# A change to a kernel

A Trainium2 kernel in raw Bass for eight cores. Each change is traced through the code before it is run; then its result is given, and at the end why.

## The inputs

From the reference program:

~~~python
kernel_name = 'mk_prb_d2_jaxref_r8_d1d3a8'
~~~

The reference program's inputs, by name, type and shape, before any split over the cores:

~~~text
L0_attn_x: float32 [4, 1024, 128]
L0_attn_WQ: float32 [128, 128]
L0_attn_WK: float32 [128, 128]
L0_attn_WO: float32 [128, 128]
L0_attn_Winv: float32 [128, 128]
L0_attn_U_b: float32 [128, 64]
L0_attn_V_b: float32 [128, 64]
L0_attn_W_b: float32 [128, 64]
L0_attn_bias_b: float32 [128]
L0_attn_U_t: float32 [128, 64]
L0_attn_V_t: float32 [128, 64]
L0_attn_W_t: float32 [128, 64]
L0_attn_X_t: float32 [128, 64]
L0_attn_bias_t: float32 [128]
L0_attn_alpha_bi: float32 []
L0_attn_alpha_tri: float32 []
L0_ffn_W1: float32 [8, 128, 512]
L0_ffn_b1: float32 [8, 512]
L0_ffn_W2: float32 [8, 256, 128]
L0_ffn_b2: float32 [8, 128]
L0_ffn_Wr: float32 [128, 8]
L0_ffn_br: float32 [8]
L1_attn_c_attn_w: float32 [128, 384]
L1_attn_c_attn_b: float32 [384]
L1_attn_c_proj_w: float32 [128, 128]
L1_attn_c_proj_b: float32 [128]
L1_ffn_w_freq_real: float32 [128, 128]
L1_ffn_w_freq_imag: float32 [128, 128]
L1_ffn_bias: float32 [128]
~~~

## The kernel

This version passes the check below. Parts that the changes do not touch are left out, as marked.

~~~python
from contextlib import ExitStack
import numpy as np
import concourse.bass as bass
from concourse import mybir
F32 = mybir.dt.float32
F32R = mybir.dt.float32r
ALU = mybir.AluOpType
ACT = mybir.ActivationFunctionType
AX = mybir.AxisListType
B, T, D, R = 4, 1024, 128, 64
E, HF = 8, 256
NH, HD = 16, 8
ST = 4
MASK = -10000.0
FAR = -1.0e38
EPS = 1e-5
N_CORES = 8
HALVES = N_CORES // B
P = 128
OWN = T // HALVES
NO = OWN // P
NG = OWN // ST
NTL = NO + 1
TOK = NTL * P
# ... lines 25 to 33 left out
KW = 2 * NG + P
HG = 4
GH = NH // HG
# ... lines 37 to 43 stand in the diff
PACK1 = dict(wrep=2 * NH * 32, wv=D, wf=2 * D, dft=3 * D, cproj=D, bqk=2 * HG, bv=D)
def columns(pack):
    at, out = 0, {}
# ... lines 47 to 50 left out
class Chain:
    def __init__(self, eng, sem):
        self.eng, self.sem, self.n = eng, sem, 0
    def __call__(self, ins):
        self.n += 1
        ins.then_inc(self.sem, 1)
        self.eng.wait_ge(self.sem, self.n)
# ... lines 58 to 76 stand in the diff
GAP_STEPS = [("V", 0, 0), ("K", 1, 0), ("K", 1, 1), ("K", 2, 0)]
def late_steps():
# ... lines 79 to 106 stand in the diff
DVE_PIECE = PIECE[0, 2]
def fill_banks():
# ... lines 109 to 120 stand in the diff
class Walk:
    def run(self, do, steps):
        for step in steps:
            self.step = step
            do(self, *step)
    def fills(self):
        return FILL_OF[self.step]
    def misc(self):
        return FILLS[self.fills()][0]
    def of_bank(self):
        return FILLS[self.fills()][1]
    def piece(self):
        return PIECE[self.step[1:]]
def build(nc, a, out):
    with ExitStack() as ctx:
        def sb(name, shape, dt=F32):
            return ctx.enter_context(nc.sbuf_tensor(name, shape, dt))
        def sem(name):
            return ctx.enter_context(nc.semaphore(name))
        banks = ctx.enter_context(nc.psum_tensor("banks", [P, 8, 512], F32))
        bank = [banks[:, i, :] for i in range(8)]
# ... lines 142 to 146 left out
        e_ = {k: early[:, v] for k, v in early_at.items()}
        w = {k: pack0[:, v] for k, v in pack0_at.items()}
        w1 = {k: pack1[:, v] for k, v in pack1_at.items()}
        ident = e_["ident"]
# ... lines 151 to 155 left out
        xst, gsum = sb("xst", [P, NX, D]), sb("gsum", [P, 3, D])
        ones = sb("ones", [P, 512])
        xnT, z, zs = sb("xnT", [P, TOK]), sb("z", [P, TOK]), sb("zs", [P, TOK])
# ... lines 159 to 165 stand in the diff
        L, Lh, Ll = sb("L", [P, 6 * R]), sb("Lh", [P, 7 * R], F32R), sb("Ll", [P, 7 * R], F32R)
        zh, zl = sb("zh", [P, TOK], F32R), sb("zl", [P, TOK], F32R)
        woT, bb = sb("woT", [P, D]), sb("bb", [P, 2])
# ... lines 169 to 175 left out
        identr = sb("identr", [P, P], F32R)
# ... lines 177 to 179 left out
        wrep = w1["wrep"].rearrange("p (k h e) -> p k h e", k=2, h=NH)
        bqs, bl, lowq = sb("bqs", [P, HG]), sb("bl", [P, 2, HG]), sb("lowq", [P, 1])
        aT, G = sb("aT", [P, 2, D]), sb("G", [P, D])
# ... lines 183 to 216 stand in the diff
        scan_ready, z_ready = sem("scan_ready"), sem("z_ready")
        zh_ready, zl_ready, Ll_ready = sem("zh_ready"), sem("zl_ready"), sem("Ll_ready")
        set1_ps, set1_sb, set2_ps, set2_sb = sem("set1_ps"), sem("set1_sb"), sem("set2_ps"), sem("set2_sb")
        bb_ready, g_ps, g_sb = sem("bb_ready"), sem("g_ps"), sem("g_sb")
        lg_ps, dif_ready, tanh_ready, w9_ready = sem("lg_ps"), sem("dif_ready"), sem("tanh_ready"), sem("w9_ready")
        w9_ps, w9T_ready, lg_used = sem("w9_ps"), sem("w9T_ready"), sem("lg_used")
        r_ps, r_act, r_dve = sem("r_ps"), sem("r_act"), sem("r_dve")
        w1h_ready, w1l_ready, w1l1_ready = sem("w1h_ready"), sem("w1l_ready"), sem("w1l1_ready")
        h_ps, sil_ready, h_used = sem("h_ps"), sem("sil_ready"), sem("h_used")
        y_ps, y_used = sem("y_ps"), sem("y_used")
        xn2_ready, xn2_ps, xn2T_ready, xn2l_ready = sem("xn2_ready"), sem("xn2_ps"), sem("xn2T_ready"), sem("xn2l_ready")
# ... lines 228 to 235 stand in the diff
        oT_ready, f_ps, out_ready, out_done = sem("oT_ready"), sem("f_ps"), sem("out_ready"), sem("out_done")
        block = ctx.enter_context(nc.Block())
        cols = [slice(lo * P, hi * P) for lo, hi in CHUNKS]
# ... lines 239 to 241 left out
        def strided(lo, hi):
            return slice(TOK + lo // ST, TOK + min(hi, OWN) // ST)
        def every(lo, hi):
# ... lines 245 to 252 stand in the diff
        def pair(p):
            return slice(p * PW, (p + 1) * PW)
        def misc_full(eng, wk):
            eng.wait_ge(m_ps, wk.fills() + 1)
        @block.sync
        def _(sp):
            sp.dma_start(x[:, LN1[0], :], a["x"][:, LN1[0], :]).then_inc(x_in, 16)
            sp.dma_start(x[:, LN1[1], :], a["x"][:, LN1[1], :]).then_inc(xo_in, 16)
            for e in range(E):
                sp.dma_start(experts[:, e, :], a["experts"][e]).then_inc(expert_in[e], 16)
                if e == 1:
                    sp.dma_start(pack0[:, 0:B1], a["pack0"][:, 0:B1]).then_inc(pack0_in, 16)
# ... lines 265 to 290 stand in the diff
            sp.wait_ge(out_done, 2 * 16)
        @block.scalar
        def _(act):
# ... lines 294 to 313 left out
            def layer1(wk, kind, g, i):
                if kind == "K":
                    misc_full(act, wk)
                    side, lo, hi = PIECES[g][i]
                    piece, n = wk.piece(), hi - lo
                    if piece >= SLOTS:
                        act.wait_ge(*converted(piece - SLOTS))
                    act.wait_ge(identr_ready, 4)
                    o = bank[wk.misc()][:, 0:n]
                    if piece == DVE_PIECE:
                        pass
                    elif side == "Q":
                        S.activation(kt[piece % SLOTS][:, 0:n], o, ACT.Identity, scale=SCALE, bias=bqs[:, g:g + 1])
                    else:
                        S.activation(kt[piece % SLOTS][:, 0:n], o, ACT.Identity, bias=w1["bqk"][:, HG + g:HG + g + 1])
                    k = "QK".index(side)
                    S.activation(hp[piece % SLOTS][:, 0:n], o, ACT.Identity, scale=(lowq[:, :], e_["low"][:, 1:2])[k],
                                 bias=bl[:, k, g:g + 1]).then_inc(hp_ready if piece == DVE_PIECE else m_used[wk.misc()], 1)
                elif kind == "V":
                    misc_full(act, wk)
                    at = 0
                    act.wait_ge(twice_ready, 2)
                    for lo, hi in V_SLOTS[i]:
                        n = (hi - lo) * D
                        last = S.activation(vaug[:, lo:hi, :, 0:HD], bank[wk.misc()][:, at:at + n]
                                            .rearrange("p (j h e) -> p j h e", h=NH, e=HD), ACT.Identity,
# ... lines 340 to 363 stand in the diff
            xh_out(0)
            high(1)
            xT_out(0)
# ... lines 367 to 375 left out
            def others():
                act.wait_ge(ln_ready, 2)
                for t in range(NTL, NX):
                    S.activation(xst[:, t, :], x[:, t, :], ACT.Identity, scale=ln[:, 5, t:t + 1],
                                 bias=ln[:, 6, t:t + 1]).then_inc(xno_ready, 1)
# ... lines 381 to 401 left out
            for c in range(2):
                n = width[c]
                for e in range(E):
# ... lines 405 to 438 left out
                    if c == 0 and e == E - 1:
# ... lines 440 to 442 left out
                        S.activation(mloc_r[:, :], mloc[:, :], ACT.Copy).then_inc(identr_ready, 1)
                        S.activation(lowq[:, :], e_["low"][:, 0:1], ACT.Copy, scale=SCALE)
                        S.activation(bl[:, 1, :], w1["bqk"][:, HG:2 * HG], ACT.Identity, scale=e_["low"][:, 1:2])
                        S.activation(bqs[:, :], w1["bqk"][:, 0:HG], ACT.Copy, scale=SCALE).then_inc(identr_ready, 1)
                        act.wait_ge(identr_ready, 3)
# ... lines 448 to 457 stand in the diff
                        xn2T_out(0)
                        act.wait_ge(shift_ps, 1)
                        S.activation(shift[:, :], bank[7][:, 0:D], ACT.Copy).then_inc(shift_sb, 1)
# ... lines 461 to 465 left out
            S.activation(aT[:, :, :], bank[0][:, 0:2 * D].rearrange("p (k n) -> p k n", k=2), ACT.Copy,
                         scale=1.0 / D).then_inc(g_sb, 1)
# ... lines 468 to 474 left out
        def _(pool):
            G_ = nc.gpsimd
            link = Chain(pool, g_chain)
            link(G_.memset(power[:, :], -0.5))
# ... lines 479 to 485 stand in the diff
            def low(e):
                pool.wait_ge(w1h_ready, e + 1)
                G_.tensor_tensor(W1l[e], experts[:, e, 0:2 * HF], W1h[e].bitcast(F32),
                                 ALU.subtract).then_inc(w1l_ready, 1)
# ... lines 490 to 503 left out
            def z_low(c):
                pool.wait_ge(zh_ready, c + 1)
                G_.tensor_tensor(zl[:, cols[c]], z[:, cols[c]], zh[:, cols[c]].bitcast(F32), ALU.subtract).then_inc(zl_ready, 1)
            z_low(0)
            low(5)
            low(6)
            z_low(1)
# ... lines 511 to 524 stand in the diff
                                      base=0, pattern=[[1, P]], channel_multiplier=-1))
                for lo, other in ((0, 64), (64, 0)):
                    last = G_.memset(mloc[lo:lo + 64, other:other + 64], FAR)
                link(last)
# ... lines 529 to 539 stand in the diff
                pool.wait_ge(twice_ready, 2)
                link(G_.tensor_copy(vaug[:, 2:, :, HD], twice[:, 1:2].unsqueeze(2).broadcast_to([P, NO, NH])))
                pool.sem_inc(mask_ready, 1)
# ... lines 543 to 552 stand in the diff
                                      fill=MASK, base=0, pattern=[[0, NO], [-1, P]], channel_multiplier=1))
                for lo, other in ((0, 64), (64, 0)):
                    last = G_.memset(mask1[lo:lo + 64, :, 2 * NG + other:2 * NG + other + 64], FAR)
# ... lines 556 to 564 left out
            masks_global()
            masks_local()
# ... lines 567 to 586 stand in the diff
                    G_.tensor_tensor(x[:, 0:NO, :], x[:, 0:NO, :], shift[:, :].unsqueeze(1).broadcast_to([P, NO, D]),
                                     ALU.add).then_inc(shifted, 1)
# ... lines 589 to 601 stand in the diff
            link = Chain(dve, d_chain)
            V = nc.vector
# ... lines 604 to 773 left out
            def layer1(wk, kind, g, i):
                if kind == "K" and wk.piece() == DVE_PIECE:
# ... lines 776 to 791 stand in the diff
                    misc_full(dve, wk)
                    V.tensor_tensor(x[:, lo:hi, :], x[:, lo:hi, :],
                                    bank[wk.misc()][:, 0:(hi - lo) * D].rearrange("p (t d) -> p t d", d=D),
                                    ALU.add).then_inc(m_used[wk.misc()], 1)
                elif kind == "A":
                    tile, n = 2 * (g % PAIRS) + i // 2, 4 * g + i
# ... lines 798 to 810 stand in the diff
                    top4 = mx[:, g % 2, :, :]
                    hi, lo = nm[:, g % 2, :, :, KQ], nm[:, g % 2, :, :, KQ + 1]
                    dve.wait_ge(a_used, 2 * GH * (g + 1))
                    V.tensor_scalar(hi, top4, -1.0, None, ALU.mult).then_inc(n_hi, 1)
                    dve.wait_ge(n_hi, g + 1)
                    V.scalar_tensor_tensor(out=lo, in0=top4, scalar=-1.0, in1=hi.bitcast(F32),
                                           op0=ALU.mult, op1=ALU.subtract).then_inc(n_ready, 1)
# ... lines 818 to 831 stand in the diff
                    heads, p = g // PAIRS, g % PAIRS
# ... lines 833 to 845 stand in the diff
            link(statistics2(1, *CHUNKS[1]))
            variance(slice(*CHUNKS[1]))
# ... lines 848 to 852 left out
        def _(pe):
            def mm(o, l, r_, first=True, last=True, **k):
                return pe.matmul(o, l, r_, start=first, stop=last, **k)
# ... lines 856 to 928 left out
            def layer1(wk, kind, g, i):
# ... lines 930 to 937 left out
                if kind == "K":
                    side, lo, hi = PIECES[g][i]
# ... lines 940 to 947 left out
                elif kind == "V":
                    pe.wait_ge(xn2T_ready, i + 1)
                    rows = [xn2T[:, s] for s in tiles]
                    rows = rows[0:3] if i == 0 else [rows[3], xn2T[:, ST - 1:OWN:ST], xn2T[:, OWN:TOK]]
                    for k, row in enumerate(rows):
                        last = mm(o[:, tiles[k]], row, w1["wv"])
                    last.then_inc(m_ps, 1)
                    values.append((m_used[wk.misc()], wk.of_bank() + 1))
# ... lines 956 to 1037 stand in the diff
                        pe.wait_ge(g_sb, 2)
                    pe.wait_ge(xn2T_ready, i + 1)
                    for t in range(lo, hi):
# ... lines 1041 to 1047 stand in the diff
                    turned[g] = (m_used[wk.misc()], wk.of_bank() + 1)
                elif kind == "F":
# ... lines 1050 to 1062 stand in the diff
                for e in range(E):
                    hidden(c, e)
                    if c == 0 and e == 0:
# ... lines 1066 to 1111 left out
                    if e or c:
                        down(*((c, e - 1) if e else (0, E - 1)))
                    if c == 1 and e == 0:
# ... lines 1115 to 1122 stand in the diff
                        mm(bank[7][:, 0:D], bvT[:, :], w1["cproj"], False, True).then_inc(shift_ps, 1)
                    if c == 1 and e == LN2_AT:
                        transposes2(0)
# ... lines 1126 to 1148 left out
    own = 1.0 / (half * OWN + np.arange(1, OWN + 1))
    other = 1.0 / ((1 - half) * OWN + ST * np.arange(1, NG + 1))
# ... lines 1151 to 1166 left out
    sp = {n[7:]: v for n, v in a.items() if n.startswith("L1_ffn_")}
    def rows(v, n=1):
# ... lines 1169 to 1189 left out
    for core in range(N_CORES):
        b, half = divmod(core, HALVES)
        made = constants(half)
        own, other = (l0["x"][b, h * OWN:(h + 1) * OWN] for h in (half, 1 - half))
        other = other.reshape(NG, ST, D)
        tiles = np.concatenate([own.reshape(NO, P, D).transpose(1, 0, 2), other[:, ST - 1:], other[:, :ST - 1]], 1)
# ... lines 1196 to 1207 left out
    for core in range(N_CORES):
        b, half = divmod(core, HALVES)
        y[b, half * OWN:(half + 1) * OWN] = got.results[core]["out_dram"].transpose(1, 0, 2).reshape(OWN, D)
    return y
~~~

## The check

Each version is built for the chip and then run in the instruction-level simulator with its race detector on. The run must end, and the outputs must be finite and agree with the reference within bounds. A version can fail by a data race, a semaphore race, a deadlock, NaN or inf, wrong values, a read of memory that it has not written, or a refusal by the build. The simulator fills memory that was never written with NaN and refuses most reads of bytes that still belong to an earlier tile.

## Change 1, to the kernel above

~~~diff
--- before.py
+++ after.py
@@ -37,7 +37,9 @@
 KQ = 3 * HD
 KM = KQ + 2
 KC = TOK + NG
-PARTS = ("local", "own", "other")
+KO = 26
+KB = 28
+PARTS = ("own", "other", "local")
 EARLY = dict(ident=P, Wr=E, br=E, desc=E, flag=1, nflag=1, otherm=1, low=2)
 PACK0 = dict(Winv=D, WO=D, WQ=D, WK=D, vb=3 * R, wb=3 * R, ub=2 * R, ut=R, xt=R, bias_b=1, bias_t=1, al_bi=1,
              al_tri=1, al_rows=1, b1=2 * HF // P * E)
@@ -58,19 +60,17 @@
 PAIRS = NO // 2
 UNITS = HG * PAIRS
 PW = 2 * P
-SETS = 2 * len(PARTS)
 MID = CHUNKS[0][1] * P
 PIECES = [[("Q", 0, MID), ("K", 0, MID), ("K", MID, TOK), ("Q", MID, OWN)],
           [("Q", 0, MID), ("K", 0, MID), ("K", MID, TOK), ("Q", MID, OWN)],
          [("Q", 0, MID), ("K", 0, MID), ("K", MID, TOK), ("Q", MID, OWN)],
          [("K", 0, OWN), ("K", OWN, TOK), ("Q", 0, OWN)]]
-KZ = 3
-MISC = "VYKMTU"
+MISC = "VYKMU"
 MB = 6
 LEAD_MB = (6, 7, 6, 7, 4, 5, 6, 7, 4, 5, 4, 7, 5, 6, 4)
-AB = ((0, 1), (2, 3))
-SB = (4, 5)
-END_SB = (1, 3, 4, 5)
+AB = (0, 1, 2)
+SB = (3, 4, 5)
+FB = (0, 1)
 OB = 7
 V_SLOTS = (((2, 5),), ((5, 6), (0, 2)))
 EARLY_STEPS = [("K", 0, 0), ("K", 0, 1)]
@@ -79,28 +79,24 @@
     steps = [("K", 0, 2), ("V", 0, 1), ("A", 0, 0), ("A", 0, 1), ("K", 0, 3), ("A", 0, 2), ("K", 1, 2), ("A", 0, 3),
              ("K", 1, 3), ("N", 0, 0), ("A", 1, 0), ("K", 2, 1), ("Y", 0, 0), ("M", 0, 0), ("A", 1, 1), ("K", 2, 3)]
     ends = [("K", 2, 2), ("K", 3, 0), ("K", 3, 1), ("K", 3, 2), ("Y", 0, 1)]
-    for u in range(UNITS - 1):
+    for u in range(UNITS):
         more = u + 1 < UNITS
+        steps += [("G", u, 0)]
         steps += [("A", u + 1, 2)] * more
-        steps += [("S", u, 0)]
+        steps += [("G", u, 1)]
         steps += [("A", u + 1, 3)] * more
-        steps += [("S", u, 1)]
         if u:
             steps += [("P", u - 1, i) for i in range(len(PARTS))] + [("O", u - 1, 0)]
-        steps += [("S", u, 2)]
+        steps += [("B", u, 0), ("L", u, 0)]
         steps += [("N", u + 1, 0), ("M", u + 1, 0)] * more
-        steps += [("S", u, 3)]
         steps += [("T", u - 1, 0)] * (u > 0)
-        steps += [("S", u, 4)]
+        steps += [("B", u, 1), ("L", u, 1)]
         if u + 2 < UNITS:
-            steps += [("A", u + 2, 0), ("S", u, 5), ("A", u + 2, 1)]
-        else:
-            steps += [("S", u, 5)]
+            steps += [("A", u + 2, 0), ("A", u + 2, 1)]
         steps += ends[u:u + 1]
     u = UNITS - 1
-    return steps + [("S", u, 0), ("S", u, 1)] + [("P", u - 1, i) for i in range(len(PARTS))] + \
-        [("O", u - 1, 0), ("S", u, 2), ("S", u, 3), ("T", u - 1, 0), ("P", u, 0), ("S", u, 4), ("S", u, 5), ("P", u, 1),
-         ("U", 0, 0), ("P", u, 2), ("F", 0, 0), ("O", u, 0), ("T", u, 0), ("U", 1, 0), ("F", 1, 0)]
+    return steps + [("U", 0, 0), ("P", u, 0), ("P", u, 1), ("F", 0, 0), ("P", u, 2), ("O", u, 0), ("T", u, 0), ("U", 1, 0),
+                    ("F", 1, 0)]
 STEPS = late_steps()
 ALL_STEPS = EARLY_STEPS + GAP_STEPS + STEPS
 PIECE = {step[1:]: n for n, step in enumerate(s for s in ALL_STEPS if s[0] == "K")}
@@ -109,12 +105,10 @@
     steps = sum(kind in MISC for kind, _, _ in ALL_STEPS)
     order = LEAD_MB + (MB,) * (steps - len(LEAD_MB))
     return [(b, order[:n].count(b)) for n, b in enumerate(order)]
-def score_bank(n):
-    k = n - UNITS * SETS + 2 * len(END_SB)
-    if k < 0:
-        return SB[n % len(SB)], n - len(SB)
-    return END_SB[k % len(END_SB)], n - len(END_SB) if k >= len(END_SB) - len(SB) else None
+def score_fills():
+    return {step: 2 * k for k, step in enumerate(s for s in STEPS if s[0] in "GL")}
 FILLS = fill_banks()
+SCORES = score_fills()
 FILL_OF = {step: n for n, step in enumerate(s for s in ALL_STEPS if s[0] in MISC)}
 FILLS_OF = {b: sum(f[0] == b for f in FILLS) for b in (4, 5, 6, 7)}
 SLOTS = 4
@@ -159,7 +153,7 @@
         carry = sb("carry", [P, 2])
         xh, xl = sb("xh", [P, TOK], F32R), sb("xl", [P, TOK], F32R)
         W1s = sb("W1s", [P, 2 * E, 2 * HF], F32R)
-        KE = GH * KC // (2 * HF)
+        KE = 6
         W1h, W1l = ([W1s[:, (k * KE + e) if e < KE else 2 * KE + k * (E - KE) + e - KE, :] for e in range(E)]
                     for k in range(2))
         UB, UTb = sb("UB", [P, D]), sb("UTb", [R + E + 1, D])
@@ -183,34 +177,34 @@
         mask1 = sb("mask1", [P, NO, KW])
         mloc, mloc_r = sb("mloc", [P, P]), sb("mloc_r", [P, P], F32R)
         bvT, shift = sb("bvT", [P, P]), sb("shift", [P, D])
-        rank, pick, twice = sb("rank", [P, P]), sb("pick", [P, P]), sb("twice", [P, 2])
+        rank, pick, twice = sb("rank", [P, P + 1]), sb("pick", [P, 2, P]), sb("twice", [P, 2])
         vall = sb("vaug", [P, (2 + NO) * NH * (HD + 1) + 32 - HD - 1])
         vaug = vall[:, 0:(2 + NO) * NH * (HD + 1)].rearrange("p (t h e) -> p t h e", t=2 + NO, h=NH)
         kt23, hp01 = sb("kt", [P, 2, 512]), sb("hp", [P, 2, 512], F32R)
         kt = [xst[:, :, :].rearrange("p (u t) d -> p u (t d)", u=2)[:, u, :] for u in range(2)] + \
              [kt23[:, u, :] for u in range(2)]
         hp = [hp01[:, u, :] for u in range(2)] + [W1s[:, 2 * KE + u, :] for u in range(2)]
-        qs, ks, qm = sb("qs", [P, HG, OWN], F32R), sb("ks", [P, 2, KC], F32R), sb("qm", [P, 2, PW], F32R)
-        kz0 = sb("kz", [P, GH, KC], F32R)
-        kz12 = W1s[:, 0:2 * KE, :].rearrange("p e n -> p (e n)").rearrange("p (k r c) -> p k r c", k=2, r=GH)
-        kz = [kz0[:, :, :], kz12[:, 0, :, :], kz12[:, 1, :, :]]
+        qs, ks0, qm = sb("qs", [P, HG, OWN], F32R), sb("ks", [P, KC], F32R), sb("qm", [P, 2, PW], F32R)
+        W1f = W1s[:, :, :].rearrange("p e n -> p (e n)")
+        km = W1f[:, 0:HG * 2 * PW].rearrange("p (g k c) -> p g k c", g=HG, k=2)
+        ks = [ks0[:, :]] + [W1f[:, HG * 2 * PW + g * KC:HG * 2 * PW + (g + 1) * KC] for g in range(HG - 1)]
+        marks, om = sb("marks", [P, 2, PW]), sb("om", [P, 1])
         junk, mx = sb("junk", [P, GH, KW]), sb("mx", [P, 2, 2, GH])
         nm = sb("nm", [P, 2, 2, GH, 32], F32R)
         rd = sb("rd", [P, 2, 2 * GH])
         free = experts[:, :, :].rearrange("p e n -> p (e n)")
-        pT = free[:, 0:8 * 512].rearrange("p (u q) -> p u q", u=8)
-        onum = free[:, 8 * 512:9 * 512].rearrange("p (u q) -> p u q", u=2)
-        on = free[:, 9 * 512:10 * 512].rearrange("p (t d) -> p t d", t=NO)
-        oT = free[:, 10 * 512:11 * 512].rearrange("p (k q) -> p k q", k=PAIRS)
+        pT = free.rearrange("p (k c) -> p k c", k=2)
+        onum, on = sb("onum", [P, 2, PW]), sb("on", [P, NO, D])
+        oT = sb("oT", [P, PAIRS, PW])
         xo_in, xh_ready, xn2h_ready = sem("xo_in"), sem("xh_ready"), sem("xn2h_ready")
         x_in, early_in, pack0_in, pack1_in = sem("x_in"), sem("early_in"), sem("pack0_in"), sem("pack1_in")
         small_in, rcount_in, b1_in = sem("small_in"), sem("rcount_in"), sem("b1_in")
         expert_in = [sem(f"expert_in{e}") for e in range(E)]
         g_chain, d_chain = sem("g_chain"), sem("d_chain")
         g_const, mask_ready, warm_ready = sem("g_const"), sem("mask_ready"), sem("warm_ready")
-        rank_ready, rank_ps, rows_ready, kz_copied = sem("rank_ready"), sem("rank_ps"), sem("rows_ready"), sem("kz_copied")
+        rank_ready, rank_ps, rows_ready = sem("rank_ready"), sem("rank_ps"), sem("rows_ready")
         shift_ps, shift_sb, shifted = sem("shift_ps"), sem("shift_sb"), sem("shifted")
-        twice_ready, strided_ready = sem("twice_ready"), sem("strided_ready")
+        twice_ready, t_used = sem("twice_ready"), sem("t_used")
         var_ready, root_ready = sem("var_ready"), sem("root_ready")
         ln_ready, xn_ready, xno_ready, gsum_ready = sem("ln_ready"), sem("xn_ready"), sem("xno_ready"), sem("gsum_ready")
         xT_ps, gT_ps, xT_ready, xl_ready = sem("xT_ps"), sem("gT_ps"), sem("xT_ready"), sem("xl_ready")
@@ -228,8 +222,8 @@
         wreph_ready, wrepl_ready, identr_ready = sem("wreph_ready"), sem("wrepl_ready"), sem("identr_ready")
         m_ps, m_used = sem("m_ps"), {b: sem(f"m_used{b}") for b in FILLS_OF}
         hp_ready = sem("hp_ready")
-        qk_ready, k_rows, kz_clear = sem("qk_ready"), [sem(f"k_rows{g}") for g in range(HG)], sem("kz_clear")
-        k0_ready = sem("k0_ready")
+        qk_ready, km_ready, t_ps = sem("qk_ready"), sem("km_ready"), sem("t_ps")
+        k0_ready, om_ready = sem("k0_ready"), sem("om_ready")
         a_ps, a_used, n_hi, n_ready, qm_ready = sem("a_ps"), sem("a_used"), sem("n_hi"), sem("n_ready"), sem("qm_ready")
         v_ready, s_ps, p_ready, p_used = sem("v_ready"), sem("s_ps"), sem("p_ready"), sem("p_used")
         on_ready, rd_ready, on_done = sem("on_ready"), sem("rd_ready"), sem("on_done")
@@ -245,8 +239,10 @@
             return slice(ST - 1, min(hi, OWN) - lo, ST)
         def converted(piece):
             if piece == DVE_PIECE:
-                return k0_ready, GH
+                return k0_ready, 1
             return qk_ready, piece + (piece < DVE_PIECE)
+        def last_keys(g):
+            return max(PIECE[g, m] for m, v in enumerate(PIECES[g]) if v[0] == "K")
         def values_of(tile, h):
             lo = (tile * NH + h) * (HD + 1)
             return vall[:, lo:lo + 32]
@@ -265,26 +261,6 @@
                 if e == 3:
                     sp.dma_start(rcount[:, :], a["rcount"]).then_inc(rcount_in, 16)
             sp.dma_start(pack1[:, :], a["pack1"]).then_inc(pack1_in, 16)
-            def layer1(wk, kind, g, i):
-                if kind == "K" and wk.piece() == (PIECE[0, 1] if g == 0 else max(
-                        PIECE[g, m] for m, v in enumerate(PIECES[g]) if v[0] == "K")):
-                    sp.wait_ge(*converted(wk.piece()))
-                    if g >= KZ:
-                        sp.wait_ge(s_ps, (g - KZ + 1) * PAIRS * SETS)
-                    n = KC if g else PIECES[0][1][2]
-                    for r in range(GH):
-                        rows = slice(32 * r, 32 * r + KM)
-                        sp.dma_start(kz[g % KZ][rows, r, 0:n].bitcast(F32),
-                                     ks[rows, g % 2, 0:n].bitcast(F32)).then_inc(k_rows[g], 16)
-            wk = Walk()
-            sp.wait_ge(rows_ready, 1)
-            sp.wait_ge(h_ps, 2 * E + 2 * KE)
-            sp.dma_start(kz[1].bitcast(F32), kz0[:, :, :].bitcast(F32)).then_inc(kz_copied, 16)
-            sp.wait_ge(kz_copied, 16)
-            wk.run(layer1, EARLY_STEPS)
-            sp.dma_start(kz[2].bitcast(F32), kz[1].bitcast(F32)).then_inc(kz_copied, 16)
-            sp.wait_ge(kz_copied, 2 * 16)
-            wk.run(layer1, GAP_STEPS + STEPS)
             for i in range(2):
                 sp.wait_ge(out_ready, i + 1)
                 sp.dma_start(out[:, 2 * i:2 * i + 2, :], x[:, 2 * i:2 * i + 2, :]).then_inc(out_done, 16)
@@ -340,24 +316,23 @@
                                             scale=twice[:, 1:2] if lo else 1.0)
                         at += n
                     last.then_inc(m_used[wk.misc()], 1)
-                elif kind == "S":
-                    n = SETS * g + i
-                    act.wait_ge(s_ps, n + 1)
-                    if n >= 8:
-                        act.wait_ge(p_used, (n - 8) // 2 + 1)
-                    S.activation(pT[:, n % 8, :], bank[score_bank(n)[0]], ACT.Exp,
-                                 bias=e_["otherm"] if PARTS[i // 2] == "other" else 0.0).then_inc(p_ready, 1)
+                elif kind in "GL":
+                    for m in range(2):
+                        f, r = SCORES[wk.step] + m, 2 * i + m
+                        act.wait_ge(s_ps, f + 1)
+                        if g >= 2:
+                            act.wait_ge(p_used, len(PARTS) * (g - 1))
+                        n, at = (2 * PW, 2 * r * PW) if kind == "G" else (PW, (2 * GH + r) * PW)
+                        S.activation(pT[:, g % 2, at:at + n], bank[SB[f % 3]][:, 0:n], ACT.Exp).then_inc(p_ready, 1)
                 elif kind == "O":
                     act.wait_ge(p_used, len(PARTS) * (g + 1))
                     if g >= 2:
-                        act.wait_ge(*normalised[g - 2])
-                    S.activation(onum[:, g % 2, :], bank[OB][:, pair(g % PAIRS)], ACT.Copy).then_inc(on_ready, 1)
-                elif kind == "T":
-                    normalised[g] = (m_used[wk.misc()], wk.of_bank() + 1)
+                        act.wait_ge(t_used, g - 1)
+                    S.activation(onum[:, g % 2, :], bank[OB][:, 0:PW], ACT.Copy).then_inc(on_ready, 1)
                 elif kind == "U":
                     misc_full(act, wk)
                     S.activation(oT[:, g, :], bank[wk.misc()][:, 0:PW], ACT.Copy).then_inc(m_used[wk.misc()], 1)
-            normalised, wk = {}, Walk()
+            wk = Walk()
             act.wait_ge(g_chain, 1)
             S.activation(warm[:, :], power[:, 0:1], ACT.Silu)
             high(0)
@@ -448,10 +423,13 @@
                         S.activation(bl[:, 0, :], bqs[:, :], ACT.Identity, scale=e_["low"][:, 0:1]).then_inc(identr_ready, 1)
                     if c == 1 and e == 1:
                         act.wait_ge(rank_ps, 1)
-                        act.wait_ge(kz_clear, 1)
-                        for r in range(GH):
-                            S.activation(kz0[:, r, TOK:KC], bank[6][:, 0:P], ACT.Copy)
-                        S.activation(bvT[:, :], bank[6][:, P:2 * P], ACT.Copy).then_inc(rows_ready, 1)
+                        for k in range(2):
+                            S.activation(marks[:, k, NG:2 * NG], bank[6][:, k * PW:k * PW + NG], ACT.Copy)
+                        S.activation(om[:, :], bank[6][:, NG:NG + 1], ACT.Copy).then_inc(om_ready, 1)
+                        act.wait_ge(om_ready, 1)
+                        S.activation(marks[:, :, 0:NG], ones[:, 0:2 * NG].rearrange("p (k n) -> p k n", k=2), ACT.Copy,
+                                     scale=om[:, :])
+                        S.activation(bvT[:, :], bank[7][:, 0:P], ACT.Copy).then_inc(rows_ready, 1)
                     if c == 1 and e == LN2_AT:
                         xn2_out(0)
                     if c == 1 and e == LN2_AT + 1:
@@ -479,7 +457,6 @@
             G_.memset(qm[:, :, :].bitcast(F32), 0.0).then_inc(warm_ready, 1)
             G_.memset(ones[:, :], 1.0)
             G_.memset(w9[:, :, 0:1], 1.0).then_inc(g_const, 1)
-            G_.memset(kz0[:, :, :].bitcast(F32), 0.0).then_inc(kz_clear, 1)
             def root(t, turn):
                 pool.wait_ge(var_ready, turn)
                 G_.tensor_tensor(ln[:, 2, t], ln[:, 1, t], power[:, t], ALU.pow).then_inc(root_ready, 1)
@@ -511,14 +488,17 @@
             low(7)
             def masks_transposed():
                 G_.memset(rank[:, :], 0.0)
-                G_.memset(pick[:, :], 0.0)
+                G_.memset(pick[:, :, :], 0.0)
                 link(G_.memset(mloc[:, :], 0.0))
                 pool.wait_ge(early_in, 16)
-                G_.tensor_copy(pick[:, 28:28 + NO], ident[:, 0:NO])
-                G_.tensor_copy(pick[:, 60:60 + NO], ident[:, NO:2 * NO])
-                link(G_.affine_select(out=rank[:, :], in_=rank[:, :], compare_op=ALU.is_ge, fill=MASK,
+                for k in range(2):
+                    rows = pick[:, k, :].rearrange("p (r e) -> p r e", r=GH)
+                    G_.tensor_copy(rows[:, :, KB:], ident[:, k * NO:(k + 1) * NO].unsqueeze(1).broadcast_to([P, GH, NO]))
+                    G_.tensor_copy(rows[:, :, KO], ident[:, 2 * NO:2 * NO + 1].broadcast_to([P, GH]))
+                G_.tensor_tensor(rank[:, P:], ident[:, 2 * NO:2 * NO + 1], e_["otherm"], ALU.mult)
+                link(G_.affine_select(out=rank[:, 0:P], in_=rank[:, 0:P], compare_op=ALU.is_ge, fill=MASK,
                                       base=0, pattern=[[-1, 2 * NO], [0, NG // (2 * NO)]], channel_multiplier=1))
-                link(G_.affine_select(out=rank[:, :], in_=rank[:, :], compare_op=ALU.not_equal, fill=FAR,
+                link(G_.affine_select(out=rank[:, 0:P], in_=rank[:, 0:P], compare_op=ALU.not_equal, fill=FAR,
                                       base=0, pattern=[[-1, 2 * NO], [0, NG // (2 * NO)]], channel_multiplier=1))
                 pool.sem_inc(rank_ready, 1)
                 link(G_.affine_select(out=mloc[:, :], in_=mloc[:, :], compare_op=ALU.is_ge, fill=MASK,
@@ -529,11 +509,10 @@
                 pool.sem_inc(mask_ready, 1)
             def clear():
                 link(G_.memset(nm[:, :, :, :, :].bitcast(F32), 0.0))
+                link(G_.memset(nm[:, :, :, :, KO].rearrange("p k t r -> p (k t) r").bitcast(F32), 1.0))
                 for half in range(2):
-                    for k in range(PAIRS):
-                        for t in range(2):
-                            block = 28 + 2 * t + half
-                            last = G_.memset(nm[64 * half:64 * half + 64, k, t, k, block:block + 1].bitcast(F32), 1.0)
+                    for t in range(2):
+                        last = G_.memset(nm[64 * half:64 * half + 64, :, t, :, KB + 2 * t + half].bitcast(F32), 1.0)
                     link(last)
                 G_.memset(vall[:, (2 + NO) * NH * (HD + 1):], 0.0)
                 G_.memset(vaug[:, 0:2, :, HD:HD + 1], 1.0)
@@ -543,10 +522,10 @@
             def masks_clear():
                 link(G_.memset(mask1[:, :, :], 0.0))
             def masks_global():
-                G_.affine_select(out=mask1[:, :, 0:NG], in_=mask1[:, :, 0:NG], compare_op=ALU.is_ge, fill=MASK,
+                G_.affine_select(out=mask1[:, :, NG:2 * NG], in_=mask1[:, :, NG:2 * NG], compare_op=ALU.is_ge, fill=MASK,
                                  base=-(ST - 1), pattern=[[P, NO], [-ST, NG]], channel_multiplier=1)
                 pool.wait_ge(early_in, 16)
-                G_.tensor_tensor(mask1[:, :, NG:2 * NG], ones[:, 0:NO * NG].rearrange("p (t k) -> p t k", t=NO),
+                G_.tensor_tensor(mask1[:, :, 0:NG], ones[:, 0:NO * NG].rearrange("p (t k) -> p t k", t=NO),
                                  e_["otherm"].unsqueeze(2).broadcast_to([P, NO, NG]), ALU.mult)
             def masks_local():
                 link(G_.affine_select(out=mask1[:, :, 2 * NG:KW], in_=mask1[:, :, 2 * NG:KW], compare_op=ALU.is_ge,
@@ -567,20 +546,25 @@
             weights_low()
             root(slice(*CHUNKS[0]), 3)
             def layer1(wk, kind, g, i):
-                if kind == "K" and wk.piece() != DVE_PIECE:
+                if kind == "K":
                     side, lo, hi = PIECES[g][i]
                     piece, n = wk.piece(), hi - lo
-                    halves = kt[piece % SLOTS][:, 0:n], hp[piece % SLOTS][:, 0:n]
-                    pool.wait_ge(m_used[wk.misc()], wk.of_bank() + 1)
-                    if g >= 2 and side == "K":
-                        pool.wait_ge(k_rows[g - 2], 16 * GH)
-                    dst = qs[:, g, lo:hi] if side == "Q" else ks[:, g % 2, lo:hi]
-                    if side == "K" and lo < OWN:
-                        at = every(lo, hi)
-                        if g:
-                            G_.tensor_tensor(ks[:, g % 2, strided(lo, hi)], halves[0][:, at], halves[1][:, at].bitcast(F32),
+                    if piece == DVE_PIECE:
+                        pool.wait_ge(k0_ready, 1)
+                    else:
+                        halves = kt[piece % SLOTS][:, 0:n], hp[piece % SLOTS][:, 0:n]
+                        pool.wait_ge(m_used[wk.misc()], wk.of_bank() + 1)
+                        if side == "K" and lo < OWN:
+                            at = every(lo, hi)
+                            G_.tensor_tensor(ks[g][:, strided(lo, hi)], halves[0][:, at], halves[1][:, at].bitcast(F32),
                                              ALU.subtract)
-                    G_.tensor_tensor(dst, halves[0], halves[1].bitcast(F32), ALU.subtract).then_inc(qk_ready, 1)
+                        dst = qs[:, g, lo:hi] if side == "Q" else ks[g][:, lo:hi]
+                        G_.tensor_tensor(dst, halves[0], halves[1].bitcast(F32), ALU.subtract).then_inc(qk_ready, 1)
+                    if piece == last_keys(g):
+                        pool.wait_ge(*converted(piece))
+                        pool.wait_ge(rows_ready, 1)
+                        G_.tensor_tensor(km[:, g, :, :], ks[g][:, OWN:KC].bitcast(F32).unsqueeze(1).broadcast_to([P, 2, PW]),
+                                         marks[:, :, :], ALU.add).then_inc(km_ready, 1)
                 elif kind == "Y" and i == 1:
                     pool.wait_ge(shift_sb, 1)
                     pool.wait_ge(m_used[wk.misc()], wk.of_bank() + 1)
@@ -589,13 +573,6 @@
             wk = Walk()
             wk.run(layer1, EARLY_STEPS)
             root(slice(*CHUNKS[1]), 4)
-            side, lo, hi = PIECES[0][1]
-            pool.wait_ge(qk_ready, 2)
-            pool.wait_ge(kz_copied, 16)
-            for r in range(GH):
-                rows = slice(32 * r, 32 * r + KM)
-                G_.tensor_copy(kz0[rows, r, strided(lo, hi)], ks[rows, 0, every(lo, hi)]).then_inc(strided_ready, 1)
-                pool.wait_ge(strided_ready, r + 1)
             wk.run(layer1, GAP_STEPS + STEPS)
         @block.vector
         def _(dve):
@@ -776,16 +753,12 @@
                     side, lo, hi = PIECES[g][i]
                     n = hi - lo
                     dve.wait_ge(hp_ready, 1)
-                    dve.wait_ge(kz_copied, 16)
-                    for r in range(GH):
-                        rows = slice(32 * r, 32 * r + KM)
-                        for dst, at in ((strided(lo, hi), every(lo, hi)), (slice(lo, hi), slice(0, n))):
-                            last = V.scalar_tensor_tensor(out=kz[0][rows, r, dst], in0=bank[wk.misc()][rows, at],
-                                                          scalar=w1["bqk"][rows, HG + g:HG + g + 1],
-                                                          in1=hp[DVE_PIECE % SLOTS][rows, at].bitcast(F32),
-                                                          op0=ALU.add, op1=ALU.subtract)
-                        last.then_inc(k0_ready, 1)
-                    dve.wait_ge(k0_ready, GH)
+                    o, part = bank[wk.misc()][:, 0:n], hp[DVE_PIECE % SLOTS][:, 0:n].bitcast(F32)
+                    for dst, at in ((slice(lo, hi), slice(0, n)), (strided(lo, hi), every(lo, hi))):
+                        last = V.scalar_tensor_tensor(out=ks[g][:, dst], in0=o[:, at], scalar=w1["bqk"][:, HG + g:HG + g + 1],
+                                                      in1=part[:, at], op0=ALU.add, op1=ALU.subtract)
+                    last.then_inc(k0_ready, 1)
+                    dve.wait_ge(k0_ready, 1)
                     dve.sem_inc(m_used[wk.misc()], 1)
                 elif kind == "Y":
                     lo, hi = CHUNKS[0] if i == 0 else (CHUNKS[1][0], NO)
@@ -798,13 +771,9 @@
                     if n == 0:
                         dve.wait_ge(mask_ready, 3)
                     dve.wait_ge(a_ps, n + 1)
-                    lo = AB[n % 2][0]
-                    scores = banks[:, lo:lo + 2, :].rearrange("p b n -> p (b n)")[:, 0:3 * PW].rearrange("p (k n) -> p k n", k=3)
                     for m in range(2):
                         r = 2 * (i % 2) + m
-                        V.tensor_tensor_reduce(junk[:, 2 * (n % 2) + m, :].rearrange("p (k n) -> p k n", k=3),
-                                               scores[:, :, m * P:(m + 1) * P],
-                                               mask1[:, tile, :].rearrange("p (k n) -> p k n", k=3),
+                        V.tensor_tensor_reduce(junk[:, 2 * (n % 2) + m, :], bank[AB[(2 * n + m) % 3]][:, 0:KW], mask1[:, tile, :],
                                                1.0, -3.0e38, ALU.add, ALU.max,
                                                mx[:, g % 2, i // 2, r:r + 1]).then_inc(a_used, 1)
                 elif kind == "N":
@@ -818,14 +787,14 @@
                 elif kind == "M":
                     misc_full(dve, wk)
                     if g >= 2:
-                        dve.wait_ge(s_ps, SETS * (g - 1))
+                        dve.wait_ge(s_ps, SCORES["L", g - 2, 1] + 2)
                     V.tensor_tensor(qm[:, g % 2, :], bank[wk.misc()][:, 0:PW],
                                     qs[:, g // PAIRS, pair(g % PAIRS)].bitcast(F32), ALU.add).then_inc(qm_ready, 1)
                     dve.wait_ge(qm_ready, g + 1)
                     dve.sem_inc(m_used[wk.misc()], 1)
                 elif kind == "T":
-                    misc_full(dve, wk)
-                    sums = bank[wk.misc()][:, 0:PW].rearrange("p (t r e) -> p t r e", t=2, r=GH)
+                    dve.wait_ge(t_ps, g + 1)
+                    sums = bank[OB][:, PW:2 * PW].rearrange("p (t r e) -> p t r e", t=2, r=GH)
                     inv = rd[:, g % 2, :].rearrange("p (t r e) -> p t r e", t=2, e=1)
                     V.reciprocal(inv, sums[:, :, :, HD:HD + 1]).then_inc(rd_ready, 1)
                     dve.wait_ge(rd_ready, g + 1)
@@ -833,13 +802,13 @@
                     V.tensor_tensor(on[:, 2 * p:2 * p + 2, heads * GH * HD:(heads + 1) * GH * HD]
                                     .rearrange("p t (r e) -> p t r e", r=GH),
                                     sums[:, :, :, 0:HD], inv.broadcast_to([P, 2, GH, HD]),
-                                    ALU.mult).then_inc(m_used[wk.misc()], 1)
+                                    ALU.mult).then_inc(t_used, 1)
                 elif kind == "F":
                     tiles = slice(2 * g, 2 * g + 2)
                     dve.wait_ge(f_ps, g + 1)
                     dve.wait_ge(shifted, 1)
                     V.tensor_tensor(x[:, tiles, :], x[:, tiles, :],
-                                    bank[AB[g][0]][:, 0:PW].rearrange("p (t d) -> p t d", d=D),
+                                    bank[FB[g]][:, 0:PW].rearrange("p (t d) -> p t d", d=D),
                                     ALU.add).then_inc(out_ready, 1)
             wk = Walk()
             wk.run(layer1, EARLY_STEPS)
@@ -956,82 +925,89 @@
                 elif kind == "A":
                     n = 4 * g + i
                     if n % (4 * PAIRS) == 0:
-                        pe.wait_ge(k_rows[heads], 16 * GH)
+                        for m, (side, lo, hi) in enumerate(PIECES[heads]):
+                            if side == "K":
+                                pe.wait_ge(*converted(PIECE[heads, m]))
                     tile = 2 * p + i // 2
                     for m, (side, lo, hi) in enumerate(PIECES[heads]):
                         if i % 2 == 0 and side == "Q" and lo <= tile * P < hi:
                             pe.wait_ge(*converted(PIECE[heads, m]))
                     if n == 0:
                         pe.wait_ge(g_sb, 2)
-                    if n < 2:
-                        pe.wait_ge(k0_ready, 2 * n + 2)
-                        pe.wait_ge(strided_ready, 2 * n + 2)
-                    if n >= 2:
-                        pe.wait_ge(a_used, 2 * (n - 1))
-                    two = slice(2 * (i % 2), 2 * (i % 2) + 2)
-                    q, k = qs[:, heads, tiles[2 * p + i // 2]], kz[heads % KZ]
-                    first, second = (bank[b].rearrange("p (k r n) -> p k r n", k=2, r=2) for b in AB[n % 2])
-                    mm(first[:, 0, :, :], q, k[:, two, TOK:KC], True, False, skip_group_check=True)
-                    mm(first[:, 1, :, :], q, k[:, two, OWN:TOK], False, True, skip_group_check=True)
-                    mm(second[:, 0, :, :], q, k[:, two, tiles[2 * p + i // 2]]).then_inc(a_ps, 1)
+                    if n:
+                        pe.wait_ge(a_used, 2 * n - 1)
+                    for k, (keys, at) in enumerate(((slice(OWN, KC), slice(0, 2 * NG)), (tiles[tile], slice(2 * NG, KW)))):
+                        for m in range(2):
+                            r = 2 * (i % 2) + m
+                            rows = slice(32 * r, 32 * r + 32)
+                            last = mm(bank[AB[(2 * n + m) % 3]][:, at], qs[rows, heads, tiles[tile]], ks[heads][rows, keys],
+                                      k == 0, k == 1, skip_group_check=True)
+                    last.then_inc(a_ps, 1)
                 elif kind == "M":
                     pe.wait_ge(n_ready, g + 1)
                     for t in range(2):
                         last = mm(o[:, tiles[t]], nm[:, g % 2, t, :, :].rearrange("p r e -> p (r e)"), identr[:, :])
                     last.then_inc(m_ps, 1)
-                elif kind == "S":
-                    n = SETS * g + i
-                    part, two = PARTS[i // 2], (2 * (i % 2), 2 * (i % 2) + 1)
-                    if i == 0:
+                elif kind in "GB":
+                    f = SCORES["G" if kind == "G" else "L", g, i]
+                    if f == 0:
+                        pe.wait_ge(xn2T_ready, 2)
+                        for b in SB[1:]:
+                            pe.wait_ge(m_used[b], FILLS_OF[b])
+                    else:
+                        pe.wait_ge(p_ready, f - 1)
+                    two = [bank[SB[(f + m) % 3]] for m in range(2)]
+                    if kind == "B":
+                        for m in range(2):
+                            mm(two[m][:, 0:PW].rearrange("p (t k) -> p t k", t=2), identr[:, :],
+                               mloc_r[:, :].unsqueeze(1).broadcast_to([P, 2, P]), True, False, skip_group_check=True)
+                    else:
                         pe.wait_ge(qm_ready, g + 1)
-                    b, before = score_bank(n)
-                    if n < len(SB):
-                        pe.wait_ge(m_used[b], FILLS_OF[b])
-                    elif before is None:
-                        pe.wait_ge(a_used, 2 * GH * UNITS)
-                    else:
-                        pe.wait_ge(p_ready, before + 1)
-                    o, q, k = bank[b], qm[:, g % 2, :], kz[heads % KZ]
-                    if part == "local":
-                        for m, r in enumerate(two):
-                            for t in range(2):
-                                mm(o[:, tiles[2 * m + t]], k[:, r, tiles[2 * p + t]], q[:, tiles[t]], m + t == 0, False,
-                                   skip_group_check=True)
-                        last = mm(o.rearrange("p (t k) -> p t k", k=P), identr[:, :],
-                                  mloc_r[:, :].unsqueeze(1).broadcast_to([P, 4, P]), False, True,
-                                  skip_group_check=True)
-                    else:
-                        keys = slice(TOK, KC) if part == "own" else slice(OWN, TOK)
-                        for m, r in enumerate(two):
-                            last = mm(o[:, pair(m)], k[:, r, keys], q, m == 0, True, skip_group_check=True)
-                    last.then_inc(s_ps, 1)
+                        pe.wait_ge(km_ready, heads + 1)
+                        for k in (1, 0):
+                            for m in range(2):
+                                rows = slice(32 * (2 * i + m), 32 * (2 * i + m) + 32)
+                                last = mm(two[m][:, (1 - k) * PW:(2 - k) * PW], km[rows, heads, p, k * NG:(k + 1) * NG],
+                                          qm[rows, g % 2, :], k == 1, k == 0, skip_group_check=True)
+                                if k == 0:
+                                    last.then_inc(s_ps, 1)
+                elif kind == "L":
+                    f = SCORES[wk.step]
+                    for t in range(2):
+                        for m in range(2):
+                            rows = slice(32 * (2 * i + m), 32 * (2 * i + m) + 32)
+                            last = mm(bank[SB[(f + m) % 3]][:, tiles[t]], ks[heads][rows, tiles[2 * p + t]],
+                                      qm[rows, g % 2, tiles[t]], False, t == 1, skip_group_check=True)
+                            if t == 1:
+                                last.then_inc(s_ps, 1)
                 elif kind == "P":
-                    n = len(PARTS) * g + i
-                    pe.wait_ge(p_ready, 2 * n + 2)
-                    if n == 0:
+                    local = PARTS[i] == "local"
+                    pe.wait_ge(p_ready, SCORES["L" if local else "G", g, 1] + 2)
+                    if g == 0 and i == 0:
                         pe.wait_ge(m_used[OB], FILLS_OF[OB])
                         for v in values:
                             pe.wait_ge(*v)
                     if i == 0 and g:
                         pe.wait_ge(on_ready, g)
-                    local = PARTS[i] == "local"
+                    if i == 0 and g >= 2:
+                        pe.wait_ge(t_used, g - 1)
                     for t in range(2 if local else 1):
                         for r in range(GH):
-                            rows, h, at = slice(32 * r, 32 * r + 32), GH * heads + r, (r % 2) * PW
-                            probs = pT[:, (2 * n + r // 2) % 8, :]
+                            rows, h = slice(32 * r, 32 * r + 32), GH * heads + r
                             if local:
-                                last = mm(bank[OB][rows, tiles[2 * p + t]], values_of(2 + 2 * p + t, h),
-                                          probs[:, at + t * P:at + (t + 1) * P], t == 0, False, skip_group_check=True)
+                                at = (2 * GH + r) * PW + t * P
+                                last = mm(bank[OB][rows, tiles[t]], values_of(2 + 2 * p + t, h),
+                                          pT[:, g % 2, at:at + P], False, t == 1, skip_group_check=True)
                             else:
-                                last = mm(bank[OB][rows, pair(p)], values_of(("own", "other").index(PARTS[i]), h),
-                                          probs[:, at:at + PW], False, PARTS[i] == "other", skip_group_check=True)
+                                at = (2 * r + i) * PW
+                                last = mm(bank[OB][rows, 0:PW], values_of(i, h), pT[:, g % 2, at:at + PW], i == 0, False,
+                                          skip_group_check=True)
                     last.then_inc(p_used, 1)
                 elif kind == "T":
                     pe.wait_ge(on_ready, g + 1)
                     for t in range(2):
-                        last = pe.transpose(o[:, tiles[t]], onum[:, g % 2, tiles[t]], ident)
-                    last.then_inc(m_ps, 1)
-                    normalised[g] = (m_used[wk.misc()], wk.of_bank() + 1)
+                        last = pe.transpose(bank[OB][:, PW + t * P:PW + (t + 1) * P], onum[:, g % 2, tiles[t]], ident)
+                    last.then_inc(t_ps, 1)
                 elif kind == "Y":
                     lo, hi = CHUNKS[0] if i == 0 else (CHUNKS[1][0], NO)
                     if i == 0:
@@ -1041,7 +1017,7 @@
                         last = mm(o[:, tiles[t - lo]], xn2T[:, tiles[t]], G[:, :])
                     last.then_inc(m_ps, 1)
                 elif kind == "U":
-                    pe.wait_ge(*normalised[UNITS - PAIRS + g])
+                    pe.wait_ge(t_used, UNITS - PAIRS + g + 1)
                     for t in range(2):
                         last = pe.transpose(o[:, tiles[t]], on[:, 2 * g + t, :], ident)
                     last.then_inc(m_ps, 1)
@@ -1050,13 +1026,13 @@
                     pe.wait_ge(*turned[g])
                     pe.wait_ge(a_used, 2 * GH * UNITS)
                     for t in range(2):
-                        last = mm(bank[AB[g][0]][:, tiles[t]], oT[:, g, tiles[t]], w1["cproj"])
+                        last = mm(bank[FB[g]][:, tiles[t]], oT[:, g, tiles[t]], w1["cproj"])
                     last.then_inc(f_ps, 1)
             def project(o, at, high, low):
                 mm(o, Lh[:, at:at + 2 * R], high, True, False)
                 mm(o, Ll[:, at:at + 2 * R], high, False, False)
                 mm(o, Lh[:, at:at + 2 * R], low, False, True).then_inc(r_ps, 1)
-            values, normalised, turned, wk = [], {}, {}, Walk()
+            values, turned, wk = [], {}, Walk()
             for c, (lo, hi) in enumerate(CHUNKS):
                 n, xc, zc = width[c], (xh[:, cols[c]], xl[:, cols[c]]), (zh[:, cols[c]], zl[:, cols[c]])
                 pe.wait_ge(xh_ready, c + 1)
@@ -1115,8 +1091,10 @@
                         pe.wait_ge(pack1_in, 16)
                         pe.wait_ge(rank_ready, 1)
                         pe.wait_ge(w9T_ready, 1)
-                        mm(bank[6][:, 0:P], pick[:, :], rank[:, :])
-                        pe.transpose(bank[6][:, P:2 * P], w1["bv"], ident).then_inc(rank_ps, 1)
+                        pe.wait_ge(r_dve, 4)
+                        mm(bank[6][:, 0:P + 1], pick[:, 0, :], rank[:, :])
+                        mm(bank[6][:, PW:PW + P], pick[:, 1, :], rank[:, 0:P])
+                        pe.transpose(bank[7][:, 0:P], w1["bv"], ident).then_inc(rank_ps, 1)
                     if c == 1 and e == LN2_AT:
                         pe.wait_ge(r_dve, 8)
                         mm(bank[7][:, 0:D], ones[0:2, 0:P], bias2[:, 0:D], True, False)
~~~

### Trace

1. Hunks in order.
 - Constants: `KO`, `KB`, reordered `PARTS`, `AB=(0,1,2)`, `SB=(3,4,5)`, `FB`; "T" leaves `MISC`.
 - Step list: S steps become G, B, L; T has no misc bank.
 - `score_fills` numbers G/L steps by twos.
 - `KE = 6`; `rank`, `pick`, `marks`, `om`, `km`, `ks`, `pT`, `onum`, `on`, `oT` are re-laid.
 - Semaphores: `km_ready`, `t_ps`, `om_ready`, `t_used` in; `kz_clear`, `kz_copied`, `k_rows`, `strided_ready` out.
 - SP: the kz copies go. ScalarE: Exp per G/L fill, `marks`. Pool: masks, `nm` ones, `ks`, `km`.
 - VectorE: K(0,2) into `ks`, one reduce per A bank, T from bank `OB`. PE: row-sliced A, G, L; T into `bank[OB][:, PW:]`.

2. Sizes: OWN=512, NG=128, TOK=640, KC=768, PW=256, UNITS=8, PAIRS=2. `W1f` has 8192 columns; `km` takes 0..2047 and `ks[1..3]` 2048..4351, blocks 0 to 8. Could they overwrite live expert weights? The first write is K(1,1), after a PE product. `hp[3]` (block 13, `W1h[7]`) was already written by ScalarE for that same piece, so that product follows the hidden products of expert 7; PE matmuls complete in order (the Trainium skill's tensor engine page). Closed on that basis; the PE lines themselves are left out. `kz` (12288 bytes) leaves and the additions are smaller, so space shrinks.

3. Is K conversion ordered before `km`? K pieces run 0 to 14 with `DVE_PIECE`=5. For g=0 `last_keys` is 5. Pool wrote `ks[0][640:736]` in piece 1. ScalarE at piece 5 waits `converted(1)`, i.e. `qk_ready` 2; then `hp_ready`, VectorE, `k0_ready`, Pool. For g=1, 2, 3 the last pieces are 7, 11, 13 and `qk_ready` reaches exactly 7, 11, 13 with one piece skipped. No stall.

4. Masks through `pick`. Column 32r+26 selects row 8 of `rank`. In columns 0:P row 8 stays 0 (8-b >= 0 for b to 7, and never equal). Column P holds otherm at row 8 only, so `om` is otherm in rows 26 of each quadrant. `marks` holds om for keys 0:NG (other), rank for NG:2NG (own); `ks[OWN:KC]` has the same order. `nm` has 1.0 at 26 and at 28+2t+half, so `qm` picks both. That `ks` and `qs` are zero in rows 26 to 31 depends on constants left out. `ones` is ordered for ScalarE through `rank_ps`, `rank_ready`.

5. `bank[7][:, 0:P]` now takes the bv transpose behind `pe.wait_ge(r_dve, 4)`. Whether later projections into bank 7 wait for ScalarE's copy sits in left-out lines; no verdict rests on it.

6. A banks: fills 2n, 2n+1 on three banks. n=0: 0,1. n=1: 2,0 with `a_used` 1. n=31: fills 62,63 reuse 59,60 and wait 61. Each bank holds one r, so row tiles do not mix. The first product clears the bank's bits and the second overwrites 256:384. `mask1` was swapped to other, own, local, which agrees.

7. Scores: fills of unit u are 8u to 8u+7, bank f%3. The wait `p_ready >= f-1` covers f-3 and f-2. f=0 waits `m_used` of 4 and 5; all 15 lead fills precede G(0,0). B opens with start, L adds. `pT` per unit is 12*256=3072 columns; P reads `(2*r+i)*PW` and `(8+r)*PW + t*P`, matching the writes. Reuse waits `p_used` 3*(g-1), so unit g-2 is consumed.

8. Bank `OB`. PE P writes 0:PW; PE T writes PW:2*PW; VectorE T reads PW:2*PW twice (reciprocal, then multiply) and only then increments `t_used`. What keeps PE's T(g) from overwriting what VectorE still reads for T(g-1)? PE T waits `on_ready` g+1. ScalarE O(g) waits `t_used` g-1, which counts T(0) to T(g-2). P(g,0) waits `t_used` g-1 as well. Neither names T(g-1).

9. Does another edge cover it? Middle trip u=3: after T(2) the list has A(5,0), A(5,1). PE's A(5,1), n=21, waits `a_used` 41, the first reduce of A(5,0), which stands after T(2) in VectorE's FIFO program. So P(3) and T(3) follow T(2)'s reads. This holds while u+2 < 8, to u=5: A(7,1) covers T(4).

10. Trip u=6: G(6,0), A(7,2), G(6,1), A(7,3), P(5), O(5), B, L, N(7), M(7), T(5), B(6,1), L(6,1). No A(8) follows, and `ends` has only five entries. Trip u=7: G(7,0), G(7,1), P(6,0..2), O(6), B(7,0), L(7,0), T(6). PE waits after its T(5):
 - `p_ready` counts, from ScalarE;
 - `qm_ready` 8, from M(7), before T(5) on VectorE;
 - `km_ready` 4, from Pool;
 - `on_ready` 6 and 7, from ScalarE;
 - `t_used` 5, i.e. T(0) to T(4).
 ScalarE's own waits here are `s_ps`, `p_used` and `t_used` 4 and 5. No misc fill lies between M(7) and U(0,0). T(5) would make `t_used` 6, which nobody awaits before PE's T(6).

11. So VectorE's T(5) reads of `bank[OB][:, PW:2*PW]` and PE's T(6) transposes into the same columns have no ordering chain. P(6,0) also writes columns 0:PW of that bank while T(5) may read it, which the PSUM page names as a same-bank, same-quadrant collision. The tail is covered: U(0,0) waits `t_used` 7 before P(7) and T(7). The hole is at units 5 and 6 alone. In time VectorE has several Exp fills of slack, so values would likely be right.

12. Remaining places. The T transposes fall between O(g) and P(g+1), so no open sum loses its bits. `onum` reuse waits `t_used` g-1, which covers g-2. U(1,0) waits `t_used` 8. F writes banks 0 and 1 after `a_used` 64.

13. Weighing: arithmetic, masks, score rotation and buffer reuse close on the printed lines. The fault met is T(6) on PE against T(5) on VectorE in bank 7, with P(6,0) as a bank conflict beside it. It shows if the detector judges by ordering rather than by simulated time. The forecast is a data race.

Verdict before the run: it fails with a data race (chance of passing: 27 in 100).

### Result

The version failed with a data race.

~~~text
PsumBankConflict: PSUM bank conflict (core 0): PE WRITE(banks) and the earlier DVE READ(banks) both use PSUM bank 7, partitions 0-31, and nothing orders them: the earlier instruction is DVE instruction #334 and engine PE is only synchronized with DVE instructions through #332.
Prior Instruction I-1228 : DVE TensorTensor wait:S[rd_ready]>=6 out=[dt.float32@on_set+320:[[512, 128], [128, 2], [1, 32]]] in=[dt.float32@banks_set+3840:[[4096, 128], [32, 8], [1, 8]], dt.float32@rd_set+8:[[16, 128], [1, 8], [0, 8]]] op=AluOpType.mult  update:S[t_used]++1
Current Instruction I-2450 :  PE Matmult wait:S[t_used]>=5 out=[dt.float32@banks_set+3584:[[4096, 32], [1, 256]]] in=[dt.float32@experts_set:[[6144, 128], [1, 256]], dt.float32@vaug_set+108:[[887, 128], [1, 32]]] start_tensor_calc=True stop_tensor_calc=False tile_size=(128, 32) tile_position=(0, 0) 
~~~

## Trying a fix

Steps 10 and 11 found this. The PE WRITE to bank 7 is `P(6,0)`, whose `t_used` wait is 5. The DVE READ, #334, is the multiply of `T(5)`, behind `rd_ready` 6; only it makes `t_used` 6. The same wait raised to `g` also closes `T(6)`, later in PE order.

~~~diff
--- before.py
+++ after.py
@@ -990,6 +990,6 @@
                     if i == 0 and g:
                         pe.wait_ge(on_ready, g)
-                    if i == 0 and g >= 2:
-                        pe.wait_ge(t_used, g - 1)
+                    if i == 0 and g:
+                        pe.wait_ge(t_used, g)
                     for t in range(2 if local else 1):
                         for r in range(GH):
~~~

With `t_used` at `g`, both reads of `T(g-1)` precede `P(g,0)`, and so PE's `T(g)` and ScalarE's `O(g)`, which waits for `p_used`. No cycle appears: `T(g-1)` stands in trip g and `P(g,0)` in trip g+1 or the tail, and VectorE's steps up to it need only earlier PE steps. The count ends at 8, with 7 the largest wait here. No space is added. The risk is a hidden fault in the tail, which closes on the printed lines, or wrong values. Chance of passing: 85 in 100.

The patched version passed the check.

The run confirms the repair in the simulator; it was not run on a chip. The patch cures the fault: `P(g,0)` now waits for both reads of `T(g-1)`. It gives up the overlap of P(6,0) with T(5)'s reads. For g from 1 to 5 the `a_used` edge already gave this order, and for g=7 the `t_used` 7 wait of `U(0,0)` did. The printed lines show no other place to mend.

## Why change 1 failed

The rule is from the Trainium skill's page on PSUM: TensorE and VectorE may not use one bank and quadrant at the same time, even at different columns. It decides the case because the change put T beside P's columns in bank 7. Before the change T lay in a misc bank, apart from P's bank.

A chip holds neither engine back: if VectorE ran late enough for the two accesses to overlap, the page gives `PSUM_COLLISION` and mostly wrong read data. How much slack VectorE has there was not measured.

The trace in hindsight. Steps 8 to 11 decided it: the lost `a_used` edge after u=5, the `t_used` counts and the shared bank.

Step 13 is false in its ranking: "The fault met is T(6) on PE against T(5)". P(6,0..2) precede T(6) on PE, and the message names P(6,0), which the step puts only beside it. T(6) against T(5) was a further missing order; the patched version closes it with the same wait.

The message settles step 13's doubt about the detector: it judges by ordering. Steps 2, 4 and 5 leaned on left-out lines for the expert products, the zero rows and the bank 7 copy, so step 13's claim that masks and buffer reuse "close on the printed lines" is too strong. Step 11's Exp slack was a guess.

To carry over. When a change moves a result into a PSUM bank that another engine already uses, check at the last loop trips that each access is ordered against the other engines' accesses to the same bank and quadrant, even at other columns, since orderings borrowed from unrelated steps can end there.
